# First raw-Bass version of the whole recommendation tower: embedding gathers, three CIN layers and the top MLP, with hand-placed semaphores

A Trainium2 kernel in raw Bass, reviewed for correctness before it was run.

## The reference

~~~python
import numpy as np
import jax
import jax.numpy as jnp
def _softmax(x, axis=-1):
    return jax.nn.softmax(x, axis=axis)
def _gelu(x):
    return jax.nn.gelu(x, approximate=True)
def _silu(x):
    return jax.nn.silu(x)
def _sigmoid(x):
    return jax.nn.sigmoid(x)
def _layernorm(x, axis=-1, eps=1e-05):
    m = jnp.mean(x, axis=axis, keepdims=True)
    v = jnp.var(x, axis=axis, keepdims=True)
    return (x - m) / jnp.sqrt(v + eps)
def _scatter_add(tgt, idx, src, axis=0):
    return tgt.at[idx].add(src)
def _segment_sum(src, seg, n):
    return jax.ops.segment_sum(src, seg, n)
kernel_name = 'mk_dlrm_tower_d1_rec_r8_05922e'
def setup_inputs(seed: int=0):
    np.random.seed(seed)
    _w = jnp.asarray
    def _rec_inputs():
        import jax
        import jax.numpy as jnp
        _tk = jax.random.key(seed)
        dense_ctx = jax.random.normal(jax.random.fold_in(_tk, 190), (512, 16), jnp.float32)
        ids = jnp.stack([jax.random.randint(jax.random.fold_in(_tk, 200 + f), (512,), 0, v, jnp.int32) for f, v in enumerate([125000, 125000, 125000, 12500, 12500, 12500, 125000, 12500, 125000, 12500, 1250, 12500, 125000, 1000, 12500, 125000, 12500, 125000, 125000, 125000, 125000, 125000, 125000, 125000, 1250, 1000, 1250, 1000, 1000, 12500, 12500, 1000, 1000, 1000, 1250, 1000, 1000, 1000, 12500])], axis=1)
        tbl_0 = 0.05 * jax.random.normal(jax.random.fold_in(_tk, 500 + 0), (125000, 16), jnp.float32)
        tbl_1 = 0.05 * jax.random.normal(jax.random.fold_in(_tk, 500 + 1), (125000, 16), jnp.float32)
        tbl_2 = 0.05 * jax.random.normal(jax.random.fold_in(_tk, 500 + 2), (125000, 16), jnp.float32)
        tbl_3 = 0.05 * jax.random.normal(jax.random.fold_in(_tk, 500 + 3), (12500, 16), jnp.float32)
        tbl_4 = 0.05 * jax.random.normal(jax.random.fold_in(_tk, 500 + 4), (12500, 16), jnp.float32)
        tbl_5 = 0.05 * jax.random.normal(jax.random.fold_in(_tk, 500 + 5), (12500, 16), jnp.float32)
        tbl_6 = 0.05 * jax.random.normal(jax.random.fold_in(_tk, 500 + 6), (125000, 16), jnp.float32)
        tbl_7 = 0.05 * jax.random.normal(jax.random.fold_in(_tk, 500 + 7), (12500, 16), jnp.float32)
        tbl_8 = 0.05 * jax.random.normal(jax.random.fold_in(_tk, 500 + 8), (125000, 16), jnp.float32)
        tbl_9 = 0.05 * jax.random.normal(jax.random.fold_in(_tk, 500 + 9), (12500, 16), jnp.float32)
        tbl_10 = 0.05 * jax.random.normal(jax.random.fold_in(_tk, 500 + 10), (1250, 16), jnp.float32)
        tbl_11 = 0.05 * jax.random.normal(jax.random.fold_in(_tk, 500 + 11), (12500, 16), jnp.float32)
        tbl_12 = 0.05 * jax.random.normal(jax.random.fold_in(_tk, 500 + 12), (125000, 16), jnp.float32)
        tbl_13 = 0.05 * jax.random.normal(jax.random.fold_in(_tk, 500 + 13), (1000, 16), jnp.float32)
        tbl_14 = 0.05 * jax.random.normal(jax.random.fold_in(_tk, 500 + 14), (12500, 16), jnp.float32)
        tbl_15 = 0.05 * jax.random.normal(jax.random.fold_in(_tk, 500 + 15), (125000, 16), jnp.float32)
        tbl_16 = 0.05 * jax.random.normal(jax.random.fold_in(_tk, 500 + 16), (12500, 16), jnp.float32)
        tbl_17 = 0.05 * jax.random.normal(jax.random.fold_in(_tk, 500 + 17), (125000, 16), jnp.float32)
        tbl_18 = 0.05 * jax.random.normal(jax.random.fold_in(_tk, 500 + 18), (125000, 16), jnp.float32)
        tbl_19 = 0.05 * jax.random.normal(jax.random.fold_in(_tk, 500 + 19), (125000, 16), jnp.float32)
        tbl_20 = 0.05 * jax.random.normal(jax.random.fold_in(_tk, 500 + 20), (125000, 16), jnp.float32)
        tbl_21 = 0.05 * jax.random.normal(jax.random.fold_in(_tk, 500 + 21), (125000, 16), jnp.float32)
        tbl_22 = 0.05 * jax.random.normal(jax.random.fold_in(_tk, 500 + 22), (125000, 16), jnp.float32)
        tbl_23 = 0.05 * jax.random.normal(jax.random.fold_in(_tk, 500 + 23), (125000, 16), jnp.float32)
        tbl_24 = 0.05 * jax.random.normal(jax.random.fold_in(_tk, 500 + 24), (1250, 16), jnp.float32)
        tbl_25 = 0.05 * jax.random.normal(jax.random.fold_in(_tk, 500 + 25), (1000, 16), jnp.float32)
        tbl_26 = 0.05 * jax.random.normal(jax.random.fold_in(_tk, 500 + 26), (1250, 16), jnp.float32)
        tbl_27 = 0.05 * jax.random.normal(jax.random.fold_in(_tk, 500 + 27), (1000, 16), jnp.float32)
        tbl_28 = 0.05 * jax.random.normal(jax.random.fold_in(_tk, 500 + 28), (1000, 16), jnp.float32)
        tbl_29 = 0.05 * jax.random.normal(jax.random.fold_in(_tk, 500 + 29), (12500, 16), jnp.float32)
        tbl_30 = 0.05 * jax.random.normal(jax.random.fold_in(_tk, 500 + 30), (12500, 16), jnp.float32)
        tbl_31 = 0.05 * jax.random.normal(jax.random.fold_in(_tk, 500 + 31), (1000, 16), jnp.float32)
        tbl_32 = 0.05 * jax.random.normal(jax.random.fold_in(_tk, 500 + 32), (1000, 16), jnp.float32)
        tbl_33 = 0.05 * jax.random.normal(jax.random.fold_in(_tk, 500 + 33), (1000, 16), jnp.float32)
        tbl_34 = 0.05 * jax.random.normal(jax.random.fold_in(_tk, 500 + 34), (1250, 16), jnp.float32)
        tbl_35 = 0.05 * jax.random.normal(jax.random.fold_in(_tk, 500 + 35), (1000, 16), jnp.float32)
        tbl_36 = 0.05 * jax.random.normal(jax.random.fold_in(_tk, 500 + 36), (1000, 16), jnp.float32)
        tbl_37 = 0.05 * jax.random.normal(jax.random.fold_in(_tk, 500 + 37), (1000, 16), jnp.float32)
        tbl_38 = 0.05 * jax.random.normal(jax.random.fold_in(_tk, 500 + 38), (12500, 16), jnp.float32)
        _rk = jax.random.fold_in(_tk, 7)
        W_top1 = 0.05 * jax.random.normal(jax.random.fold_in(_tk, 801), (400, 512), jnp.float32)
        W_top2 = 0.0441942 * jax.random.normal(jax.random.fold_in(_tk, 802), (512, 256), jnp.float32)
        W_top3 = 0.0625 * jax.random.normal(jax.random.fold_in(_tk, 803), (256, 1), jnp.float32)
        b_top1 = jnp.zeros((512,), jnp.float32)
        b_top2 = jnp.zeros((256,), jnp.float32)
        return (dense_ctx, ids, tbl_0, tbl_1, tbl_2, tbl_3, tbl_4, tbl_5, tbl_6, tbl_7, tbl_8, tbl_9, tbl_10, tbl_11, tbl_12, tbl_13, tbl_14, tbl_15, tbl_16, tbl_17, tbl_18, tbl_19, tbl_20, tbl_21, tbl_22, tbl_23, tbl_24, tbl_25, tbl_26, tbl_27, tbl_28, tbl_29, tbl_30, tbl_31, tbl_32, tbl_33, tbl_34, tbl_35, tbl_36, tbl_37, tbl_38, W_top1, b_top1, W_top2, b_top2, W_top3)
    dense_ctx, ids, tbl_0, tbl_1, tbl_2, tbl_3, tbl_4, tbl_5, tbl_6, tbl_7, tbl_8, tbl_9, tbl_10, tbl_11, tbl_12, tbl_13, tbl_14, tbl_15, tbl_16, tbl_17, tbl_18, tbl_19, tbl_20, tbl_21, tbl_22, tbl_23, tbl_24, tbl_25, tbl_26, tbl_27, tbl_28, tbl_29, tbl_30, tbl_31, tbl_32, tbl_33, tbl_34, tbl_35, tbl_36, tbl_37, tbl_38, W_top1, b_top1, W_top2, b_top2, W_top3 = _rec_inputs()
    def _L0_rec_setup():
        import jax, jax.numpy as jnp
        import numpy as np
        B, F0, D = (512, 39, 16)
        CIN = [128, 128, 128]
        def _cin_layer(X0, Xi, W, b):
            H = W.shape[0]
            F0_, Fi = (X0.shape[1], Xi.shape[1])
            Wr = W.reshape(H, F0_, Fi)
            return jnp.einsum('hjk,bjd,bkd->bhd', Wr, X0, Xi) + b[None, :, None]
        key = jax.random.key(seed)
        ks = jax.random.split(key, 4)
        x = jax.random.normal(ks[0], (B, F0, D), dtype=jnp.float32)
        fields = [F0] + CIN
        inp = {'embedded_features': x}
        for i in range(len(CIN)):
            cin = F0 * fields[i]
            cout = fields[i + 1]
            kw = jax.random.fold_in(ks[1], i)
            inp[f'W{i}'] = jax.random.normal(kw, (cout, cin), dtype=jnp.float32) / np.sqrt(cin)
            inp[f'b{i}'] = jnp.zeros((cout,), dtype=jnp.float32)
        return inp
    _L0_rec_all = _L0_rec_setup()
    _L0_rec_in = {k: v for k, v in _L0_rec_all.items() if k in ('W0', 'b0', 'W1', 'b1', 'W2', 'b2')}
    del _L0_rec_all
    return {'dense_ctx': dense_ctx, 'ids': ids, 'tbl_0': tbl_0, 'tbl_1': tbl_1, 'tbl_2': tbl_2, 'tbl_3': tbl_3, 'tbl_4': tbl_4, 'tbl_5': tbl_5, 'tbl_6': tbl_6, 'tbl_7': tbl_7, 'tbl_8': tbl_8, 'tbl_9': tbl_9, 'tbl_10': tbl_10, 'tbl_11': tbl_11, 'tbl_12': tbl_12, 'tbl_13': tbl_13, 'tbl_14': tbl_14, 'tbl_15': tbl_15, 'tbl_16': tbl_16, 'tbl_17': tbl_17, 'tbl_18': tbl_18, 'tbl_19': tbl_19, 'tbl_20': tbl_20, 'tbl_21': tbl_21, 'tbl_22': tbl_22, 'tbl_23': tbl_23, 'tbl_24': tbl_24, 'tbl_25': tbl_25, 'tbl_26': tbl_26, 'tbl_27': tbl_27, 'tbl_28': tbl_28, 'tbl_29': tbl_29, 'tbl_30': tbl_30, 'tbl_31': tbl_31, 'tbl_32': tbl_32, 'tbl_33': tbl_33, 'tbl_34': tbl_34, 'tbl_35': tbl_35, 'tbl_36': tbl_36, 'tbl_37': tbl_37, 'tbl_38': tbl_38, 'W_top1': W_top1, 'b_top1': b_top1, 'W_top2': W_top2, 'b_top2': b_top2, 'W_top3': W_top3, 'L0_rec_W0': _L0_rec_in['W0'], 'L0_rec_b0': _L0_rec_in['b0'], 'L0_rec_W1': _L0_rec_in['W1'], 'L0_rec_b1': _L0_rec_in['b1'], 'L0_rec_W2': _L0_rec_in['W2'], 'L0_rec_b2': _L0_rec_in['b2']}
def reference(dense_ctx, ids, tbl_0, tbl_1, tbl_2, tbl_3, tbl_4, tbl_5, tbl_6, tbl_7, tbl_8, tbl_9, tbl_10, tbl_11, tbl_12, tbl_13, tbl_14, tbl_15, tbl_16, tbl_17, tbl_18, tbl_19, tbl_20, tbl_21, tbl_22, tbl_23, tbl_24, tbl_25, tbl_26, tbl_27, tbl_28, tbl_29, tbl_30, tbl_31, tbl_32, tbl_33, tbl_34, tbl_35, tbl_36, tbl_37, tbl_38, W_top1, b_top1, W_top2, b_top2, W_top3, L0_rec_W0, L0_rec_b0, L0_rec_W1, L0_rec_b1, L0_rec_W2, L0_rec_b2):
    import jax
    import jax.numpy as jnp
    def _L0_rec_ref(embedded_features, W0, b0, W1, b1, W2, b2):
        import jax, jax.numpy as jnp
        import numpy as np
        B, F0, D = (512, 39, 16)
        CIN = [128, 128, 128]
        def _cin_layer(X0, Xi, W, b):
            H = W.shape[0]
            F0_, Fi = (X0.shape[1], Xi.shape[1])
            Wr = W.reshape(H, F0_, Fi)
            return jnp.einsum('hjk,bjd,bkd->bhd', Wr, X0, Xi) + b[None, :, None]
        X0 = embedded_features
        Ws = [(W0, b0), (W1, b1), (W2, b2)]
        Xi = X0
        res = []
        for W, b in Ws:
            Xi = _cin_layer(X0, Xi, W, b)
            res.append(Xi.sum(axis=2))
        return jnp.concatenate(res, axis=1)
    e = jnp.stack([tbl_0[ids[:, 0]], tbl_1[ids[:, 1]], tbl_2[ids[:, 2]], tbl_3[ids[:, 3]], tbl_4[ids[:, 4]], tbl_5[ids[:, 5]], tbl_6[ids[:, 6]], tbl_7[ids[:, 7]], tbl_8[ids[:, 8]], tbl_9[ids[:, 9]], tbl_10[ids[:, 10]], tbl_11[ids[:, 11]], tbl_12[ids[:, 12]], tbl_13[ids[:, 13]], tbl_14[ids[:, 14]], tbl_15[ids[:, 15]], tbl_16[ids[:, 16]], tbl_17[ids[:, 17]], tbl_18[ids[:, 18]], tbl_19[ids[:, 19]], tbl_20[ids[:, 20]], tbl_21[ids[:, 21]], tbl_22[ids[:, 22]], tbl_23[ids[:, 23]], tbl_24[ids[:, 24]], tbl_25[ids[:, 25]], tbl_26[ids[:, 26]], tbl_27[ids[:, 27]], tbl_28[ids[:, 28]], tbl_29[ids[:, 29]], tbl_30[ids[:, 30]], tbl_31[ids[:, 31]], tbl_32[ids[:, 32]], tbl_33[ids[:, 33]], tbl_34[ids[:, 34]], tbl_35[ids[:, 35]], tbl_36[ids[:, 36]], tbl_37[ids[:, 37]], tbl_38[ids[:, 38]]], axis=1)
    z = _L0_rec_ref(e, L0_rec_W0, L0_rec_b0, L0_rec_W1, L0_rec_b1, L0_rec_W2, L0_rec_b2)
    z = z.reshape(z.shape[0], -1)
    h = jnp.concatenate([z, dense_ctx], axis=1)
    h = jnp.maximum(h @ W_top1 + b_top1, 0.0)
    h = jnp.maximum(h @ W_top2 + b_top2, 0.0)
    y = h @ W_top3
    return y
_drawn_inputs = setup_inputs
def setup_inputs(seed=0):
    import zlib
    import numpy as np
    out = dict(_drawn_inputs(seed))
    spreads = {'b_top1': (0.0, 0.1),
     'b_top2': (0.0, 0.1),
     'L0_rec_b0': (0.0, 0.1),
     'L0_rec_b1': (0.0, 0.1),
     'L0_rec_b2': (0.0, 0.1)}
    factors = {'tbl_0': 8.0,
     'tbl_1': 6.311,
     'tbl_2': 5.347,
     'tbl_3': 7.092,
     'tbl_4': 8.0,
     'tbl_5': 8.0,
     'tbl_6': 8.0,
     'tbl_7': 6.921,
     'tbl_8': 8.0,
     'tbl_9': 8.0,
     'tbl_10': 8.0,
     'tbl_11': 6.361,
     'tbl_12': 8.0,
     'tbl_13': 8.0,
     'tbl_14': 4.308,
     'tbl_15': 5.997,
     'tbl_16': 8.0,
     'tbl_17': 8.0,
     'tbl_18': 8.0,
     'tbl_19': 6.028,
     'tbl_20': 7.17,
     'tbl_21': 8.0,
     'tbl_22': 8.0,
     'tbl_23': 8.0,
     'tbl_24': 8.0,
     'tbl_25': 7.184,
     'tbl_26': 5.78,
     'tbl_27': 8.0,
     'tbl_28': 8.0,
     'tbl_29': 8.0,
     'tbl_30': 6.985,
     'tbl_31': 6.124,
     'tbl_32': 8.0,
     'tbl_33': 6.159,
     'tbl_34': 8.0,
     'tbl_35': 7.858,
     'tbl_36': 8.0,
     'tbl_37': 6.918,
     'tbl_38': 8.0,
     'L0_rec_W0': 3.079}
    for name, (base, spread) in spreads.items():
        noise = np.random.default_rng([zlib.crc32(name.encode()), seed]).standard_normal(out[name].shape)
        drawn = base * np.exp(spread * noise) if base else spread * noise
        out[name] = jnp.asarray(drawn.astype(out[name].dtype))
    for name, factor in factors.items():
        out[name] = (out[name] * factor).astype(out[name].dtype)
    return out
~~~

## The kernel

A first version; none has passed the check yet.

The kernel gathers 39 embedding fields through a DRAM scratch, then runs 16 groups of four 128-row tiles as a software pipeline over all five engines. Layer 0 uses the symmetry of the field pairs. Layer 1 multiplies float32r hi/lo splits of x1 and W1 and scales the PSUM chunks on ScalarE and VectorE. Layer 2 is reduced to a per-sample matrix G, so its sum over d comes before its weights. Weight staging borrows G and the top MLP borrows `prod`; counted semaphores order everything.

~~~python
from contextlib import ExitStack
import concourse.bass as bass
from concourse import mybir
B, F, D, H = 512, 39, 16, 128
P = 128
COLS = 512
TILES_PER_GROUP = COLS // P
GROUPS = B * D // COLS
TILES = GROUPS * TILES_PER_GROUP
GB = COLS // D
TB = P // D
QUARTERS = B // P
FD = F * D
J1 = F + 1
SHIFTS = F // 2 + 1
PER_BLOCK = P // F
BLOCKS = -(-SHIFTS // PER_BLOCK)
ROWS = [F * min(PER_BLOCK, SHIFTS - PER_BLOCK * b) for b in range(BLOCKS)]
PAIRS = PER_BLOCK * F
LO = 64
STACK = LO + F
UNITS = COLS // H
CHUNKS = -(-F // UNITS)
WIDTH = [min(UNITS, F - UNITS * c) for c in range(CHUNKS)]
T_BANKS = 5
ACT_CHUNKS = [0, 1, 3, 4, 6, 7, 9]
DVE_CHUNKS = [c for c in range(CHUNKS) if c not in ACT_CHUNKS]
NA, ND = len(ACT_CHUNKS), len(DVE_CHUNKS)
RED = 4
HR = H // RED
X0_COPIES = 5
W2_SLOT = 5
W2_LOADS = -(-F // W2_SLOT)
W2_SLOTS = 3
PIECES = [(0, 2), (2, 3), (3, 4)]
TOP1, TOP2 = 512, 256
M1, M2 = TOP1 // P, TOP2 // P
SEL_AT = [8 + 3 * b for b in range(BLOCKS)]
PAIR_AT = [11 + 3 * b for b in range(BLOCKS)]
def tower_program(nc, ids, tables, dense_t, pair_a, pair_b, w1, w2, b0, b1, b2,
                  top1, top_b1, top2, top_b2, top3, select, consts, out):
    f32, f32r, i32 = mybir.dt.float32, mybir.dt.float32r, mybir.dt.int32
    ALU = mybir.AluOpType
    ACT = mybir.ActivationFunctionType
    AX = mybir.AxisListType
    ctx = ExitStack()
    with ctx:
        def sb(name, shape, dt=f32):
            return ctx.enter_context(nc.sbuf_tensor(name, shape, dt))
        def pb(name, shape):
            return ctx.enter_context(nc.psum_tensor(name, shape, f32))
        def sem(name):
            return ctx.enter_context(nc.semaphore(name))
        idx = sb("idx", [P, QUARTERS * F], i32)
        emb = sb("emb", [P, 2, FD])
        emb_dram = nc.dram_tensor("emb_scratch", (B, FD), f32, kind="Internal").ap()
        rep = sb("rep", [PAIRS, COLS])
        raw = sb("raw", [STACK, COLS])
        stack = sb("stack", [STACK, COLS], f32r)
        x0t = sb("x0t", [P, TILES_PER_GROUP, J1])
        diag = sb("diag", [P, 2, TB, J1])
        pairs = sb("pairs", [PAIRS, 2, COLS])
        x1_hi = sb("x1_hi", [P, COLS], f32r)
        x1_lo = sb("x1_lo", [P, COLS], f32r)
        prod = sb("prod", [P, 2, J1, H])
        x2 = sb("x2", [P, 2, H])
        G = sb("G", [P, J1, B])
        w1_hi = sb("w1_hi", [P, F * H], f32r)
        w1_lo = sb("w1_lo", [P, F * H], f32r)
        w2_ring = sb("w2_ring", [P, W2_SLOTS, W2_SLOT * H])
        w_pair = sb("w_pair", [PAIRS, BLOCKS, H])
        sel = sb("sel", [STACK, BLOCKS * PAIRS + J1], f32r)
        mask = sb("mask", [P, TB])
        z0 = sb("z0", [P, B])
        z2 = sb("z2", [P, B])
        dense = sb("dense", [D, B])
        bias = sb("bias", [P, 2 + M1 + M2])
        bias16 = sb("bias16", [P, 2])
        w3 = sb("w3", [P, M2])
        y = sb("y", [1, B])
        flat_g = G[:, :, :].rearrange("p j b -> p (j b)")
        w1_raw = flat_g[:, 0:F * H]
        at = F * H
        pair_a_raw = flat_g[0:PAIRS, at:at + BLOCKS * H]
        at += BLOCKS * H
        pair_b_raw = flat_g[0:PAIRS, at:at + BLOCKS * H]
        at += BLOCKS * H
        sel_raw = flat_g[0:STACK, at:at + BLOCKS * PAIRS + J1]
        flat_p = prod[:, :, :, :].rearrange("p a j h -> p (a j h)")
        wt1 = flat_p[:, 0:4 * TOP1].rearrange("p (c n) -> p c n", c=4)
        wt2 = flat_p[:, 4 * TOP1:4 * TOP1 + M1 * TOP2].rearrange("p (c n) -> p c n", c=M1)
        at = 4 * TOP1 + M1 * TOP2
        h1 = flat_p[:, at:at + M1 * B].rearrange("p (c n) -> p c n", c=M1)
        at += M1 * B
        h2 = flat_p[:, at:at + M2 * B].rearrange("p (c n) -> p c n", c=M2)
        t_bank = [pb(f"t_bank{i}", [P, COLS]) for i in range(T_BANKS)]
        sel_bank = pb("sel_bank", [P, COLS])
        x1_bank = pb("x1_bank", [P, COLS])
        small_bank = pb("small_bank", [P, COLS])
        g_psum = small_bank[:, 0:TB * J1].rearrange("p (b j) -> p b j", b=TB)
        x0t_psum = small_bank[:, TB * J1:TB * J1 + J1]
        ids_loaded = sem("ids_loaded")
        w_loaded = sem("w_loaded")
        small_loaded = sem("small_loaded")
        zeroed = sem("zeroed")
        gathered = [sem(f"gathered{q}") for q in range(QUARTERS)]
        emb_stored = [sem(f"emb_stored{q}") for q in range(QUARTERS)]
        w_split_hi = sem("w_split_hi")
        w_split_lo = sem("w_split_lo")
        sel_ready = sem("sel_ready")
        wpair_ready = sem("wpair_ready")
        x0_loaded = sem("x0_loaded")
        stack_hi = sem("stack_hi")
        stack_lo = sem("stack_lo")
        x0t_mm = sem("x0t_mm")
        x0t_ready = sem("x0t_ready")
        sel_mm = sem("sel_mm")
        pair_ready = sem("pair_ready")
        pair_mm = sem("pair_mm")
        x1_hi_ready = sem("x1_hi_ready")
        x1_lo_ready = sem("x1_lo_ready")
        z0_ready = sem("z0_ready")
        t_mm = sem("t_mm")
        act_scaled = sem("act_scaled")
        dve_scaled = sem("dve_scaled")
        summed = sem("summed")
        diag_ready = sem("diag_ready")
        g_mm = sem("g_mm")
        g_copied = sem("g_copied")
        w2_loaded = [sem(f"w2_loaded{i}") for i in range(W2_SLOTS)]
        w2_used = sem("w2_used")
        z2_mm = sem("z2_mm")
        z_ready = sem("z_ready")
        top_loaded = sem("top_loaded")
        top_mm = sem("top_mm")
        h_ready = sem("h_ready")
        y_ready = sem("y_ready")
        y_stored = sem("y_stored")
        block = ctx.enter_context(nc.Block())
        def scaled_before(t, c):
            tile, chunk = (t, c - T_BANKS) if c >= T_BANKS else (t - 1, c - T_BANKS + CHUNKS)
            if chunk in ACT_CHUNKS:
                return act_scaled, tile * NA + (ACT_CHUNKS.index(chunk) + 1)
            return dve_scaled, tile * ND + (DVE_CHUNKS.index(chunk) + 1)
        @block.sync
        def _(sp):
            sp.dma_start(idx[:, :].rearrange("p (q f) -> p q f", q=QUARTERS),
                         ids.rearrange("(q p) f -> p q f", p=P)).then_inc(ids_loaded, 16)
            sp.dma_start(sel_raw, select).then_inc(w_loaded, 16)
            sp.dma_start(pair_a_raw, pair_a).then_inc(w_loaded, 16)
            sp.dma_start(pair_b_raw, pair_b).then_inc(w_loaded, 16)
            sp.dma_start(w1_raw, w1).then_inc(w_loaded, 16)
            for slot in range(2):
                sp.dma_start(prod[:, slot, F, :], b1.to_broadcast([P, H])).then_inc(small_loaded, 16)
            sp.dma_start(mask[:, :], consts).then_inc(small_loaded, 16)
            sp.dma_start(bias[:, 0:1], b0).then_inc(small_loaded, 16)
            sp.dma_start(bias[:, 1:2], b2).then_inc(small_loaded, 16)
            sp.dma_start(bias[:, 2:2 + M1], top_b1).then_inc(small_loaded, 16)
            sp.dma_start(bias[:, 2 + M1:], top_b2).then_inc(small_loaded, 16)
            sp.dma_start(w3[:, :], top3).then_inc(small_loaded, 16)
            sp.dma_start(dense[:, :], dense_t).then_inc(small_loaded, 16)
            for i in range(W2_SLOTS):
                sp.dma_start(w2_ring[:, i, :], w2[:, i * W2_SLOT * H:(i + 1) * W2_SLOT * H]).then_inc(w2_loaded[i], 16)
            sp.wait_ge(zeroed, 1)
            def load_x0(g):
                src = emb_dram[bass.ds(g * GB, GB), :].rearrange("b (f d) -> f b d", d=D)
                for dst, row in ((rep, 0), (rep, F), (rep, 2 * F), (raw, 0), (raw, LO)):
                    sp.dma_start(dst[row:row + F, :].rearrange("f (b d) -> f b d", d=D), src).then_inc(x0_loaded, 16)
            for q in range(QUARTERS):
                sp.wait_ge(emb_stored[q], 16)
                with sp.Fori(0, GROUPS // QUARTERS) as i:
                    g = i + q * (GROUPS // QUARTERS)
                    sp.wait_ge(pair_ready, g * BLOCKS)
                    sp.wait_ge(stack_lo, g)
                    load_x0(g)
            sp.wait_ge(summed, TILES * RED)
            for c in range(3):
                sp.dma_start(wt1[:, c, :], top1[c * P:(c + 1) * P, :]).then_inc(top_loaded, 16)
            sp.dma_start(wt1[0:D, 3, :], top1[3 * P:3 * P + D, :]).then_inc(top_loaded, 16)
            sp.dma_start(wt2, top2.rearrange("(c p) n -> p c n", p=P)).then_inc(top_loaded, 16)
            for i in range(W2_SLOTS, W2_LOADS):
                n = min(W2_SLOT, F - i * W2_SLOT)
                sp.wait_ge(w2_used, i - W2_SLOTS + 1)
                sp.dma_start(w2_ring[:, i % W2_SLOTS, 0:n * H],
                             w2[:, i * W2_SLOT * H:(i * W2_SLOT + n) * H]).then_inc(w2_loaded[i % W2_SLOTS], 16)
            sp.wait_ge(y_ready, 1)
            sp.dma_start(out.rearrange("b o -> o b"), y[:, :]).then_inc(y_stored, 16)
            sp.wait_ge(y_stored, 16)
        @block.gpsimd
        def _(pool):
            pool.memset(raw[:, :], 0.0).then_inc(zeroed, 1)
            pool.memset(x0t[:, :, :], 1.0).then_inc(zeroed, 1)
            pool.wait_ge(ids_loaded, 16)
            def gather(q, f):
                if q >= 2 and f == 0:
                    pool.wait_ge(emb_stored[q - 2], 16)
                pool.indirect_dma_start(
                    out=emb[:, q % 2, f * D:(f + 1) * D], out_offset=None, in_=tables[f],
                    in_offset=bass.IndirectOffsetOnAxis(ap=idx[:, q * F + f:q * F + f + 1], axis=0),
                ).then_inc(gathered[q], 16)
            def store(q):
                pool.wait_ge(gathered[q], 16 * F)
                pool.dma_start(emb_dram[q * P:(q + 1) * P, :], emb[:, q % 2, :]).then_inc(emb_stored[q], 16)
            def diagonal(t, slot, first):
                pool.wait_ge(x0t_ready, t + 1)
                if not first:
                    pool.wait_ge(g_mm, t - 1)
                pool.tensor_tensor(
                    diag[:, slot % 2, :, :],
                    x0t[:, slot:slot + 1, :].to_broadcast([P, TB, J1]),
                    mask[:, :].unsqueeze(2).to_broadcast([P, TB, J1]), ALU.mult).then_inc(diag_ready, 1)
            for f in range(F):
                gather(0, f)
            store(0)
            pool.wait_ge(small_loaded, 16 * 9)
            per_quarter = TILES // QUARTERS
            share = -(-F // (per_quarter - 1))
            for q in range(QUARTERS - 1):
                for i in range(per_quarter):
                    for f in range(i * share, min((i + 1) * share, F)):
                        gather(q + 1, f)
                    if i * share < F <= (i + 1) * share:
                        store(q + 1)
                    t = q * per_quarter + i
                    diagonal(t, t % TILES_PER_GROUP, t < 2)
            with pool.Fori(GROUPS - GROUPS // QUARTERS, GROUPS) as g:
                for s in range(TILES_PER_GROUP):
                    diagonal(g * TILES_PER_GROUP + s, s, False)
        @block.tensor
        def _(pe):
            def select_pairs(g, b):
                if b == 0:
                    pe.wait_ge(stack_lo, g + 1)
                if not (b == 0 and isinstance(g, int) and g == 0):
                    pe.wait_ge(pair_ready, g * BLOCKS + b)
                pe.matmul(sel_bank[0:ROWS[b], :], sel[:, b * PAIRS:b * PAIRS + ROWS[b]], stack[:, :],
                          start=True, stop=True).then_inc(sel_mm, 1)
            def pair_product(g, b):
                pe.wait_ge(pair_ready, g * BLOCKS + (b + 1))
                if b == 0 and not (isinstance(g, int) and g == 0):
                    pe.wait_ge(x1_lo_ready, g * len(PIECES))
                    pe.wait_ge(z0_ready, g)
                pe.matmul(x1_bank[:, :], w_pair[0:ROWS[b], b, :], pairs[0:ROWS[b], b % 2, :],
                          start=b == 0, stop=b == BLOCKS - 1).then_inc(pair_mm, 1)
            def transpose_x0(g, s):
                if s == 0:
                    pe.wait_ge(stack_lo, g + 1)
                if not (s == 0 and isinstance(g, int) and g == 0):
                    pe.wait_ge(x0t_ready, g * TILES_PER_GROUP + s)
                pe.matmul(x0t_psum, stack[:, s * P:(s + 1) * P], sel[:, BLOCKS * PAIRS:],
                          start=True, stop=True).then_inc(x0t_mm, 1)
            def g_product(t, slot):
                pe.wait_ge(summed, (t + 1) * RED)
                pe.wait_ge(diag_ready, t + 1)
                if not (isinstance(t, int) and t == 0):
                    pe.wait_ge(g_copied, t)
                pe.matmul(small_bank[:, 0:TB * J1], x2[:, slot % 2, :],
                          diag[:, slot % 2, :, :].rearrange("p b j -> p (b j)"),
                          start=True, stop=True).then_inc(g_mm, 1)
            def t_chunk(t, s, c, first_tile):
                if not (first_tile and c < T_BANKS):
                    pe.wait_ge(*scaled_before(t, c))
                cols = slice(c * COLS, c * COLS + WIDTH[c] * H)
                acc = t_bank[c % T_BANKS][:, 0:WIDTH[c] * H]
                hi, lo = x1_hi[:, s * P:(s + 1) * P], x1_lo[:, s * P:(s + 1) * P]
                pe.matmul(acc, hi, w1_hi[:, cols], start=True, stop=False)
                pe.matmul(acc, hi, w1_lo[:, cols], start=False, stop=False)
                pe.matmul(acc, lo, w1_hi[:, cols], start=False, stop=True).then_inc(t_mm, 1)
            def group(g, first=False, last=False):
                for s in range(TILES_PER_GROUP):
                    t = g * TILES_PER_GROUP + s
                    piece = 0 if s < 2 else s - 1
                    pe.wait_ge(x1_lo_ready, g * len(PIECES) + (piece + 1))
                    for c in range(CHUNKS):
                        p = s * CHUNKS + c
                        t_chunk(t, s, c, first and s == 0)
                        if p == 2:
                            transpose_x0(g, TILES_PER_GROUP - 1)
                        if c == 3 and not (first and s < 2):
                            g_product(t - 2, s)
                        if not last:
                            if c == 6 and s > 0:
                                transpose_x0(g + 1, s - 1)
                            if p in SEL_AT:
                                select_pairs(g + 1, SEL_AT.index(p))
                            if p in PAIR_AT:
                                pair_product(g + 1, PAIR_AT.index(p))
            pe.wait_ge(sel_ready, 1)
            pe.wait_ge(wpair_ready, 1)
            for b in range(BLOCKS):
                select_pairs(0, b)
                if b < TILES_PER_GROUP - 1:
                    transpose_x0(0, b)
                if b > 0:
                    pair_product(0, b - 1)
            pair_product(0, BLOCKS - 1)
            pe.wait_ge(w_split_lo, 1)
            group(0, first=True)
            with pe.Fori(1, GROUPS - 1) as g:
                group(g)
            group(GROUPS - 1, last=True)
            g_product(TILES - 2, 0)
            g_product(TILES - 1, 1)
            pe.wait_ge(g_copied, TILES)
            for j in range(F):
                i, k = j // W2_SLOT, j % W2_SLOT
                if k == 0:
                    pe.wait_ge(w2_loaded[i % W2_SLOTS], 16 * (i // W2_SLOTS + 1))
                mm = pe.matmul(t_bank[0][:, :], w2_ring[:, i % W2_SLOTS, k * H:(k + 1) * H], G[:, j, :],
                               start=j == 0, stop=j == F - 1)
                if k == W2_SLOT - 1 or j == F - 1:
                    mm.then_inc(w2_used, 1)
            pe.wait_ge(top_loaded, 16 * 5)
            pe.wait_ge(z_ready, 1)
            feats = [z0[:, :], G[:, F, :], dense[:, :], z2[:, :]]
            weights = [(0, P), (1, P), (3, D), (2, P)]
            for m in range(M1):
                for n in range(3):
                    w, k = weights[n]
                    pe.matmul(t_bank[1 + m][:, :], wt1[0:k, w, m * P:(m + 1) * P], feats[n],
                              start=n == 0, stop=False)
            pe.wait_ge(z_ready, 2)
            for m in range(M1):
                pe.matmul(t_bank[1 + m][:, :], wt1[:, 2, m * P:(m + 1) * P], feats[3],
                          start=False, stop=True).then_inc(top_mm, 1)
            for m in range(M2):
                for c in range(M1):
                    pe.wait_ge(h_ready, c + 1)
                    mm = pe.matmul((sel_bank, x1_bank)[m][:, :], wt2[:, c, m * P:(m + 1) * P], h1[:, c, :],
                                   start=c == 0, stop=c == M1 - 1)
                mm.then_inc(top_mm, 1)
            for m in range(M2):
                pe.wait_ge(h_ready, M1 + m + 1)
                mm = pe.matmul(small_bank[0:1, :], w3[:, m:m + 1], h2[:, m, :], start=m == 0, stop=m == M2 - 1)
            mm.then_inc(top_mm, 1)
        @block.scalar
        def _(act):
            def copy_x0t(g, s, first):
                t = g * TILES_PER_GROUP + s
                act.wait_ge(x0t_mm, t + 1)
                if not first:
                    prev = t - TILES_PER_GROUP
                    act.wait_ge(act_scaled, (prev + 1) * NA)
                    act.wait_ge(dve_scaled, (prev + 1) * ND)
                    act.wait_ge(diag_ready, prev + 1)
                act.activation(x0t[:, s, 0:F], x0t_psum[:, 0:F], ACT.Copy).then_inc(x0t_ready, 1)
            def split_x0_hi(g, first):
                act.wait_ge(x0_loaded, (g + 1) * (16 * X0_COPIES))
                if not first:
                    act.wait_ge(x0t_mm, g * TILES_PER_GROUP)
                    act.wait_ge(sel_mm, g * BLOCKS)
                act.activation(stack[:, :], raw[:, :], ACT.Copy).then_inc(stack_hi, 1)
            def split_x1_hi(g, i, first):
                a, b = PIECES[i]
                if i == 0:
                    act.wait_ge(pair_mm, (g + 1) * BLOCKS)
                if not first:
                    act.wait_ge(t_mm, (g - 1) * (TILES_PER_GROUP * CHUNKS) + b * CHUNKS)
                act.activation(x1_hi[:, a * P:b * P], x1_bank[:, a * P:b * P], ACT.Identity,
                               bias=bias[:, 0:1]).then_inc(x1_hi_ready, 1)
            def copy_g(t, g, s):
                act.wait_ge(g_mm, t + 1)
                act.activation(G[:, :, bass.ds(g * GB + s * TB, TB)].rearrange("p j b -> p b j"),
                               g_psum, ACT.Copy).then_inc(g_copied, 1)
            def scale_chunk(t, s, c, first):
                act.wait_ge(t_mm, t * CHUNKS + (c + 1))
                if c == ACT_CHUNKS[0]:
                    act.wait_ge(x0t_ready, t + 1)
                    if not (first and s < 2):
                        act.wait_ge(summed, (t - 1) * RED)
                for u in range(WIDTH[c]):
                    j = c * UNITS + u
                    last = act.activation(prod[:, s % 2, j, :], t_bank[c % T_BANKS][:, u * H:(u + 1) * H],
                                          ACT.Copy, scale=x0t[:, s, j:j + 1])
                last.then_inc(act_scaled, 1)
            def group(g, first=False, last=False):
                for s in range(TILES_PER_GROUP):
                    t = g * TILES_PER_GROUP + s
                    for c in ACT_CHUNKS:
                        scale_chunk(t, s, c, first)
                        if s == 0 and c == 0:
                            split_x1_hi(g, 2, first)
                        if s == 0 and c == 1:
                            copy_x0t(g, TILES_PER_GROUP - 1, first)
                        if c == 4 and not (first and s < 2):
                            copy_g(t - 2, g if s >= 2 else g - 1, (s - 2) % TILES_PER_GROUP)
                        if not last:
                            if s == 0 and c == 3:
                                split_x0_hi(g + 1, False)
                            if s > 0 and c == 7:
                                copy_x0t(g + 1, s - 1, False)
                            if s == 3 and c == 0:
                                split_x1_hi(g + 1, 0, False)
                            if s == 3 and c == 1:
                                split_x1_hi(g + 1, 1, False)
            act.wait_ge(w_loaded, 16 * 4)
            act.activation(sel[:, :], sel_raw, ACT.Copy).then_inc(sel_ready, 1)
            act.activation(w1_hi[:, :], w1_raw, ACT.Copy).then_inc(w_split_hi, 1)
            act.wait_ge(zeroed, 2)
            act.wait_ge(small_loaded, 16 * 9)
            split_x0_hi(0, True)
            for s in range(TILES_PER_GROUP - 1):
                copy_x0t(0, s, True)
            split_x1_hi(0, 0, True)
            split_x1_hi(0, 1, True)
            group(0, first=True)
            with act.Fori(1, GROUPS - 1) as g:
                group(g)
            group(GROUPS - 1, last=True)
            copy_g(TILES - 2, GROUPS - 1, 2)
            copy_g(TILES - 1, GROUPS - 1, 3)
            act.wait_ge(w2_used, W2_LOADS)
            act.activation(z2[:, :], t_bank[0][:, :], ACT.Identity, bias=bias16[:, 1:2]).then_inc(z_ready, 1)
            for m in range(M1):
                act.wait_ge(top_mm, m + 1)
                act.activation(h1[:, m, :], t_bank[1 + m][:, :], ACT.Relu, bias=bias[:, 2 + m:3 + m]).then_inc(h_ready, 1)
            for m in range(M2):
                act.wait_ge(top_mm, M1 + m + 1)
                act.activation(h2[:, m, :], (sel_bank, x1_bank)[m][:, :], ACT.Relu,
                               bias=bias[:, 2 + M1 + m:3 + M1 + m]).then_inc(h_ready, 1)
            act.wait_ge(top_mm, M1 + M2 + 1)
            act.activation(y[:, :], small_bank[0:1, :], ACT.Copy).then_inc(y_ready, 1)
        @block.vector
        def _(dve):
            def split_x0_lo(g):
                dve.wait_ge(stack_hi, g + 1)
                dve.tensor_tensor(stack[LO:STACK, :], raw[LO:STACK, :], stack[LO:STACK, :],
                                  ALU.subtract).then_inc(stack_lo, 1)
            def form_pairs(g, b, first):
                dve.wait_ge(sel_mm, g * BLOCKS + (b + 1))
                if not (first and b < 2):
                    dve.wait_ge(pair_mm, g * BLOCKS + max(b - 1, 0))
                dve.tensor_tensor(pairs[0:ROWS[b], b % 2, :], sel_bank[0:ROWS[b], :], rep[0:ROWS[b], :],
                                  ALU.mult).then_inc(pair_ready, 1)
            def split_x1_lo(g, i):
                a, b = PIECES[i]
                dve.wait_ge(x1_hi_ready, g * len(PIECES) + (i + 1))
                dve.scalar_tensor_tensor(out=x1_lo[:, a * P:b * P], in0=x1_bank[:, a * P:b * P],
                                         scalar=bias[:, 0:1], in1=x1_hi[:, a * P:b * P],
                                         op0=ALU.add, op1=ALU.subtract).then_inc(x1_lo_ready, 1)
            def sum_z0(g):
                dve.wait_ge(pair_mm, (g + 1) * BLOCKS)
                dve.tensor_reduce(z0[:, bass.ds(g * GB, GB)],
                                  x1_bank[:, :].rearrange("p (b d) -> p b d", d=D), AX.X, ALU.add)\
                   .then_inc(z0_ready, 1)
            def scale_chunk(t, s, c, first):
                dve.wait_ge(t_mm, t * CHUNKS + (c + 1))
                if c == DVE_CHUNKS[0]:
                    dve.wait_ge(x0t_ready, t + 1)
                    if not (first and s < 2):
                        dve.wait_ge(summed, (t - 1) * RED)
                j, n = c * UNITS, WIDTH[c]
                dve.tensor_tensor(prod[:, s % 2, j:j + n, :],
                                  t_bank[c % T_BANKS][:, 0:n * H].rearrange("p (j h) -> p j h", h=H),
                                  x0t[:, s, j:j + n].unsqueeze(2).to_broadcast([P, n, H]),
                                  ALU.mult).then_inc(dve_scaled, 1)
            def sum_over_j(t, slot, i, first):
                if i == 0:
                    dve.wait_ge(act_scaled, (t + 1) * NA)
                    dve.wait_ge(dve_scaled, (t + 1) * ND)
                    if not first:
                        dve.wait_ge(g_mm, t - 1)
                h = slice(i * HR, (i + 1) * HR)
                dve.tensor_reduce(x2[:, slot % 2, h], prod[:, slot % 2, :, h].rearrange("p j h -> p h j"),
                                  AX.X, ALU.add).then_inc(summed, 1)
            def group(g, first=False, last=False):
                for s in range(TILES_PER_GROUP):
                    t = g * TILES_PER_GROUP + s
                    for c in range(CHUNKS):
                        p = s * CHUNKS + c
                        if c in DVE_CHUNKS:
                            scale_chunk(t, s, c, first)
                        if not last:
                            if p in SEL_AT:
                                form_pairs(g + 1, SEL_AT.index(p), False)
                            if p == 5:
                                split_x0_lo(g + 1)
                            if p == 32:
                                split_x1_lo(g + 1, 0)
                            if p == 33:
                                split_x1_lo(g + 1, 1)
                            if p == 35:
                                sum_z0(g + 1)
                        if p == 2:
                            split_x1_lo(g, 2)
                        if c in (3, 5, 6, 8) and not (first and s == 0):
                            sum_over_j(t - 1, s + 1, (3, 5, 6, 8).index(c), first and s < 3)
            dve.wait_ge(w_loaded, 16 * 4)
            dve.tensor_tensor(w_pair[:, :, :].rearrange("p c h -> p (c h)"), pair_a_raw, pair_b_raw,
                              ALU.add).then_inc(wpair_ready, 1)
            dve.wait_ge(w_split_hi, 1)
            dve.tensor_tensor(w1_lo[:, :], w1_raw, w1_hi[:, :], ALU.subtract).then_inc(w_split_lo, 1)
            dve.wait_ge(small_loaded, 16 * 9)
            dve.tensor_scalar(bias16[:, :], bias[:, 0:2], float(D), None, ALU.mult).then_inc(zeroed, 1)
            split_x0_lo(0)
            for b in range(BLOCKS):
                form_pairs(0, b, True)
            split_x1_lo(0, 0)
            split_x1_lo(0, 1)
            sum_z0(0)
            group(0, first=True)
            with dve.Fori(1, GROUPS - 1) as g:
                group(g)
            group(GROUPS - 1, last=True)
            for i in range(RED):
                sum_over_j(TILES - 1, 1, i, False)
            dve.wait_ge(zeroed, 3)
            dve.wait_ge(z0_ready, GROUPS)
            dve.tensor_scalar(z0[:, :], z0[:, :], bias16[:, 0:1], None, ALU.add).then_inc(z_ready, 1)
def kernel(**inputs):
    import numpy as np
    import concourse.bacc as _bacc
    from concourse.bass_utils import run_bass_kernel_spmd as _run
    w0 = np.asarray(inputs["L0_rec_W0"]).reshape(H, F, F)
    zero = np.zeros((F, H), w0.dtype)
    def shifted(w, first):
        wide = np.concatenate([w, w], axis=1).reshape(F * 2 * F, H)
        rows = [wide[s:s + (F - 1) * (2 * F + 1) + 1:2 * F + 1] for s in range(SHIFTS)]
        if not first:
            rows[0] = zero
        rows += [zero] * (BLOCKS * PER_BLOCK - SHIFTS)
        return np.ascontiguousarray(np.stack(rows).reshape(BLOCKS, PAIRS, H).transpose(1, 0, 2)).reshape(PAIRS, BLOCKS * H)
    def by_k(w):
        return np.ascontiguousarray(np.asarray(w).reshape(H, F, H).transpose(2, 1, 0)).reshape(H, F * H)
    select = np.zeros((STACK, BLOCKS * PAIRS + J1), np.float32)
    for row in (0, LO):
        for s in range(SHIFTS):
            for j in range(F):
                select[row + (j + s) % F, s * F + j] = 1.0
        for j in range(F):
            select[row + j, BLOCKS * PAIRS + j] = 1.0
    same = np.zeros((P, TB), np.float32)
    for p in range(P):
        same[p, p // D] = 1.0
    arrays = {
        "ids": np.ascontiguousarray(inputs["ids"]),
        "dense_t": np.ascontiguousarray(np.asarray(inputs["dense_ctx"]).T),
        "pair_a": shifted(w0.transpose(1, 2, 0), True),
        "pair_b": shifted(w0.transpose(2, 1, 0), False),
        "w1": by_k(inputs["L0_rec_W1"]),
        "w2": by_k(inputs["L0_rec_W2"]),
        "b0": np.asarray(inputs["L0_rec_b0"]).reshape(H, 1),
        "b1": np.asarray(inputs["L0_rec_b1"]).reshape(1, H),
        "b2": np.asarray(inputs["L0_rec_b2"]).reshape(H, 1),
        "top1": np.ascontiguousarray(inputs["W_top1"]),
        "top_b1": np.ascontiguousarray(np.asarray(inputs["b_top1"]).reshape(M1, P).T),
        "top2": np.ascontiguousarray(inputs["W_top2"]),
        "top_b2": np.ascontiguousarray(np.asarray(inputs["b_top2"]).reshape(M2, P).T),
        "top3": np.ascontiguousarray(np.asarray(inputs["W_top3"]).reshape(M2, P).T),
        "select": select,
        "consts": same,
    }
    for f in range(F):
        arrays[f"tbl_{f}"] = np.ascontiguousarray(inputs[f"tbl_{f}"])
    nc = _bacc.Bacc("TRN2", target_bir_lowering=False, num_devices=1)
    aps = {n: nc.dram_tensor(f"in_{n}", a.shape, mybir.dt.from_np(a.dtype), kind="ExternalInput").ap()
           for n, a in arrays.items()}
    out = nc.dram_tensor("out_y", (B, 1), mybir.dt.float32, kind="ExternalOutput").ap()
    tables = [aps.pop(f"tbl_{f}") for f in range(F)]
    tower_program(nc, tables=tables, out=out, **aps)
    r = _run(nc, [{f"in_{n}": a for n, a in arrays.items()}], core_ids=[0])
    return r.results[0]["out_y"]
~~~

## The check

The check is the build for the chip, then a run in the instruction-level simulator with its race detector on. The run must end, and the outputs must be finite and agree with the reference within bounds. The ways it can end:

A. it passes
B. a data race: two accesses to the same memory (SBUF, PSUM or DRAM) that nothing orders, a PSUM bank conflict among them
C. a semaphore race: a wait that different increments can meet, or an increment or clear that is not ordered with a wait and can change what the wait sees
D. deadlock or hang: instructions wait on each other for ever, whether the build finds the cycle, the simulator stops, or the run times out
E. NaN or inf turns up in an output or on the way
F. wrong values: finite, but they differ from the reference by more than the check allows
G. a read of memory that was never written or still holds another tile's data, or an access out of bounds
H. the build refuses the kernel: no space, an operand or instruction that the hardware rules do not allow, or a check of the builder such as low-precision accumulation
I. the chip stops the program with an error

## The review, before the run

**Space.** SBUF adds up to about 209,960 bytes per partition against roughly 212,992 usable. PSUM uses 5+1+1+1 = 8 banks. The views fit: 7,643 of 20,480 columns in G, 6,144 of 10,240 in `prod`.

**Algebra.** The 20 cyclic shifts of 39 fields give 780 pairs, each once. `w_pair` adds both orders, and `shifted` zeroes the second copy at shift 0. Column 39 of `x0t` is 1.0, so `G[:, F, :]` is z1. Row F of `prod` carries b1. The select matmul adds hi and lo rows, and rows 39 to 63 of `raw` are zeroed. Safe.

**Counts, safe.**
- `small_loaded`: 9 DMAs, wait 144. `w_loaded`: 4, wait 64. `top_loaded`: 5, wait 80.
- `w2_used`: j = 4, 9, …, 34 and 38 give 8.
- `x0_loaded`: 80 per group. The next five loads are issued only after `stack_lo`, which follows the wait on the previous 80.

**Buffers, safe.**
- `pairs`: `pair_mm >= 7g + max(b-1, 0)` covers both slots.
- `stack`: rewritten after `x0t_mm` and `sel_mm`.
- `x0t`: rewritten after both scalers and `diag_ready`.
- `prod`: reused after `summed >= 4(t-1)`.
- `x1_bank`: rewritten after `x1_lo_ready` and `z0_ready`.
- `t_bank`: the owner from `scaled_before` is right for all ten chunks.
- G staging: its last read precedes `w_split_lo`, then PE, `g_mm` and `copy_g`.

**Deadlock.** `store(q+1)` comes after `diagonal(16q+11)`, which needs `g_mm >= 16q+10`. PE gives that in tile 16q+11, before ScalarE needs the new rows in tile 16q+12. VectorE at p=8+3b waits for PE at the same p, while PE needs only earlier VectorE work. No cycle found.

**Least trust: semaphores that two engines increment.**

`zeroed` receives +1 from `pool.memset(raw…)`, +1 from `pool.memset(x0t…)` and +1 from VectorE's `bias16` instruction. SP waits `sp.wait_ge(zeroed, 1)`, meaning the `raw` memset. ScalarE waits `act.wait_ge(zeroed, 2)`, meaning both memsets.

VectorE reaches its increment after `w_loaded`, `w_split_hi` and `small_loaded`. SP issues those loads before its own wait, and nothing on that path comes from GpSimd. So the VectorE increment is ordered neither with the memsets nor after SP's wait. A value of 1 can be {raw} or {bias16}; a value of 2 can be {raw, x0t} or {raw, bias16}. The memsets are expected to win in time, but no code line forces it. Only `dve.wait_ge(zeroed, 3)` has a unique meaning.

`z_ready` repeats the pattern. ScalarE increments it for z2 and VectorE for z0. PE takes `pe.wait_ge(z_ready, 1)` as leave to read z0. VectorE's z0 update comes after its last `summed`, and nothing orders it before ScalarE's z2 increment. A checker that asks which increments can meet a wait should object. `zeroed` comes first, before any group runs. Separate semaphores would close both.

**Second risk: PSUM banks.** `small_bank` holds `g_psum` (columns 0–319) and `x0t_psum` (320–359). In tile s=0, PE issues `transpose_x0(g, 3)` at p=2 and `g_product` at c=3. That product does not wait for ScalarE's `copy_x0t(g, 3)`. Likewise `transpose_x0(g+1, s-1)` at c=6 does not wait for `copy_g(t-2)`.

The columns differ but the bank and quadrants are the same. The Trainium skill's PSUM page says that such accesses on two engines collide, read against read included. By that rule `x1_bank` is also exposed: `split_x1_hi(0, 1)` on ScalarE can overlap `split_x1_lo(0, 0)` on VectorE. These come after the `bias16` increment, so a checker that reports as it goes meets `zeroed` first.

**Same engine.** The RAW places on ScalarE and VectorE carry waits: `x0t_ready` on ScalarE, `dve_scaled`, `z0_ready` and `zeroed` 3 on VectorE.

**Numerics.** Three float32r products per chunk drop only lo×lo. The other products are fp32.

A 8%, B 26%, C 47%, D 3%, E 1%, F 4%, G 2%, H 8%, I 1%

Forecast: C.

## The result

The version failed with a semaphore race.

~~~text
SemaphoreRace: DVE (I-2478) increments semaphore 103:zeroed from 2 to 3 and is not ordered after SP (I-70)'s wait for it >= 1, which can be met by Pool (I-189) (incremented it to 1) and also by this update: on hardware the wait may pass after either.
~~~

## The repair

A later version passed the same check. Against the failing version:

~~~diff
--- before.py
+++ after.py
@@ -60,6 +60,7 @@
         x0t = sb("x0t", [P, TILES_PER_GROUP, J1])
         diag = sb("diag", [P, 2, TB, J1])
         pairs = sb("pairs", [PAIRS, 2, COLS])
+        x1 = sb("x1", [P, COLS])
         x1_hi = sb("x1_hi", [P, COLS], f32r)
         x1_lo = sb("x1_lo", [P, COLS], f32r)
         prod = sb("prod", [P, 2, J1, H])
@@ -75,7 +76,7 @@
         z2 = sb("z2", [P, B])
         dense = sb("dense", [D, B])
         bias = sb("bias", [P, 2 + M1 + M2])
-        bias16 = sb("bias16", [P, 2])
+        bias16 = sb("bias16", [P, 1])
         w3 = sb("w3", [P, M2])
         y = sb("y", [1, B])
         flat_g = G[:, :, :].rearrange("p j b -> p (j b)")
@@ -102,7 +103,9 @@
         ids_loaded = sem("ids_loaded")
         w_loaded = sem("w_loaded")
         small_loaded = sem("small_loaded")
-        zeroed = sem("zeroed")
+        raw_zeroed = sem("raw_zeroed")
+        ones_set = sem("ones_set")
+        bias16_ready = sem("bias16_ready")
         gathered = [sem(f"gathered{q}") for q in range(QUARTERS)]
         emb_stored = [sem(f"emb_stored{q}") for q in range(QUARTERS)]
         w_split_hi = sem("w_split_hi")
@@ -117,6 +120,7 @@
         sel_mm = sem("sel_mm")
         pair_ready = sem("pair_ready")
         pair_mm = sem("pair_mm")
+        x1_ready = sem("x1_ready")
         x1_hi_ready = sem("x1_hi_ready")
         x1_lo_ready = sem("x1_lo_ready")
         z0_ready = sem("z0_ready")
@@ -129,8 +133,7 @@
         g_copied = sem("g_copied")
         w2_loaded = [sem(f"w2_loaded{i}") for i in range(W2_SLOTS)]
         w2_used = sem("w2_used")
-        z2_mm = sem("z2_mm")
-        z_ready = sem("z_ready")
+        z2_ready = sem("z2_ready")
         top_loaded = sem("top_loaded")
         top_mm = sem("top_mm")
         h_ready = sem("h_ready")
@@ -161,7 +164,7 @@
             sp.dma_start(dense[:, :], dense_t).then_inc(small_loaded, 16)
             for i in range(W2_SLOTS):
                 sp.dma_start(w2_ring[:, i, :], w2[:, i * W2_SLOT * H:(i + 1) * W2_SLOT * H]).then_inc(w2_loaded[i], 16)
-            sp.wait_ge(zeroed, 1)
+            sp.wait_ge(raw_zeroed, 1)
             def load_x0(g):
                 src = emb_dram[bass.ds(g * GB, GB), :].rearrange("b (f d) -> f b d", d=D)
                 for dst, row in ((rep, 0), (rep, F), (rep, 2 * F), (raw, 0), (raw, LO)):
@@ -188,8 +191,8 @@
             sp.wait_ge(y_stored, 16)
         @block.gpsimd
         def _(pool):
-            pool.memset(raw[:, :], 0.0).then_inc(zeroed, 1)
-            pool.memset(x0t[:, :, :], 1.0).then_inc(zeroed, 1)
+            pool.memset(raw[:, :], 0.0).then_inc(raw_zeroed, 1)
+            pool.memset(x0t[:, :, :], 1.0).then_inc(ones_set, 1)
             pool.wait_ge(ids_loaded, 16)
             def gather(q, f):
                 if q >= 2 and f == 0:
@@ -238,20 +241,22 @@
             def pair_product(g, b):
                 pe.wait_ge(pair_ready, g * BLOCKS + (b + 1))
                 if b == 0 and not (isinstance(g, int) and g == 0):
-                    pe.wait_ge(x1_lo_ready, g * len(PIECES))
-                    pe.wait_ge(z0_ready, g)
+                    pe.wait_ge(x1_ready, g)
                 pe.matmul(x1_bank[:, :], w_pair[0:ROWS[b], b, :], pairs[0:ROWS[b], b % 2, :],
                           start=b == 0, stop=b == BLOCKS - 1).then_inc(pair_mm, 1)
-            def transpose_x0(g, s):
+            def transpose_x0(g, s, copied=None):
                 if s == 0:
                     pe.wait_ge(stack_lo, g + 1)
                 if not (s == 0 and isinstance(g, int) and g == 0):
                     pe.wait_ge(x0t_ready, g * TILES_PER_GROUP + s)
+                if copied is not None:
+                    pe.wait_ge(g_copied, copied)
                 pe.matmul(x0t_psum, stack[:, s * P:(s + 1) * P], sel[:, BLOCKS * PAIRS:],
                           start=True, stop=True).then_inc(x0t_mm, 1)
-            def g_product(t, slot):
+            def g_product(t, slot, transposed):
                 pe.wait_ge(summed, (t + 1) * RED)
                 pe.wait_ge(diag_ready, t + 1)
+                pe.wait_ge(x0t_ready, transposed)
                 if not (isinstance(t, int) and t == 0):
                     pe.wait_ge(g_copied, t)
                 pe.matmul(small_bank[:, 0:TB * J1], x2[:, slot % 2, :],
@@ -275,12 +280,13 @@
                         p = s * CHUNKS + c
                         t_chunk(t, s, c, first and s == 0)
                         if p == 2:
-                            transpose_x0(g, TILES_PER_GROUP - 1)
-                        if c == 3 and not (first and s < 2):
-                            g_product(t - 2, s)
+                            transpose_x0(g, TILES_PER_GROUP - 1, None if first else t - 2)
+                        if c == 5 and not (first and s < 2):
+                            ahead = 0 if last else max(s - 1, 0)
+                            g_product(t - 2, s, (g + 1) * TILES_PER_GROUP + ahead)
                         if not last:
-                            if c == 6 and s > 0:
-                                transpose_x0(g + 1, s - 1)
+                            if c == 8 and s > 0:
+                                transpose_x0(g + 1, s - 1, None if first and s < 2 else t - 1)
                             if p in SEL_AT:
                                 select_pairs(g + 1, SEL_AT.index(p))
                             if p in PAIR_AT:
@@ -299,8 +305,8 @@
             with pe.Fori(1, GROUPS - 1) as g:
                 group(g)
             group(GROUPS - 1, last=True)
-            g_product(TILES - 2, 0)
-            g_product(TILES - 1, 1)
+            g_product(TILES - 2, 0, TILES)
+            g_product(TILES - 1, 1, TILES)
             pe.wait_ge(g_copied, TILES)
             for j in range(F):
                 i, k = j // W2_SLOT, j % W2_SLOT
@@ -311,7 +317,7 @@
                 if k == W2_SLOT - 1 or j == F - 1:
                     mm.then_inc(w2_used, 1)
             pe.wait_ge(top_loaded, 16 * 5)
-            pe.wait_ge(z_ready, 1)
+            pe.wait_ge(z0_ready, GROUPS)
             feats = [z0[:, :], G[:, F, :], dense[:, :], z2[:, :]]
             weights = [(0, P), (1, P), (3, D), (2, P)]
             for m in range(M1):
@@ -319,7 +325,7 @@
                     w, k = weights[n]
                     pe.matmul(t_bank[1 + m][:, :], wt1[0:k, w, m * P:(m + 1) * P], feats[n],
                               start=n == 0, stop=False)
-            pe.wait_ge(z_ready, 2)
+            pe.wait_ge(z2_ready, 1)
             for m in range(M1):
                 pe.matmul(t_bank[1 + m][:, :], wt1[:, 2, m * P:(m + 1) * P], feats[3],
                           start=False, stop=True).then_inc(top_mm, 1)
@@ -350,14 +356,18 @@
                     act.wait_ge(x0t_mm, g * TILES_PER_GROUP)
                     act.wait_ge(sel_mm, g * BLOCKS)
                 act.activation(stack[:, :], raw[:, :], ACT.Copy).then_inc(stack_hi, 1)
+            def bias_x1(g, first):
+                act.wait_ge(pair_mm, (g + 1) * BLOCKS)
+                if not first:
+                    act.wait_ge(x1_lo_ready, g * len(PIECES))
+                    act.wait_ge(z0_ready, g)
+                act.activation(x1[:, :], x1_bank[:, :], ACT.Identity, bias=bias[:, 0:1]).then_inc(x1_ready, 1)
             def split_x1_hi(g, i, first):
                 a, b = PIECES[i]
-                if i == 0:
-                    act.wait_ge(pair_mm, (g + 1) * BLOCKS)
+                act.wait_ge(x1_ready, g + 1)
                 if not first:
                     act.wait_ge(t_mm, (g - 1) * (TILES_PER_GROUP * CHUNKS) + b * CHUNKS)
-                act.activation(x1_hi[:, a * P:b * P], x1_bank[:, a * P:b * P], ACT.Identity,
-                               bias=bias[:, 0:1]).then_inc(x1_hi_ready, 1)
+                act.activation(x1_hi[:, a * P:b * P], x1[:, a * P:b * P], ACT.Copy).then_inc(x1_hi_ready, 1)
             def copy_g(t, g, s):
                 act.wait_ge(g_mm, t + 1)
                 act.activation(G[:, :, bass.ds(g * GB + s * TB, TB)].rearrange("p j b -> p b j"),
@@ -380,27 +390,29 @@
                         scale_chunk(t, s, c, first)
                         if s == 0 and c == 0:
                             split_x1_hi(g, 2, first)
-                        if s == 0 and c == 1:
+                        if s == 0 and c == 3:
                             copy_x0t(g, TILES_PER_GROUP - 1, first)
-                        if c == 4 and not (first and s < 2):
+                        if c == 6 and not (first and s < 2):
                             copy_g(t - 2, g if s >= 2 else g - 1, (s - 2) % TILES_PER_GROUP)
                         if not last:
-                            if s == 0 and c == 3:
+                            if s == 0 and c == 4:
                                 split_x0_hi(g + 1, False)
-                            if s > 0 and c == 7:
+                            if s > 0 and c == 9:
                                 copy_x0t(g + 1, s - 1, False)
                             if s == 3 and c == 0:
+                                bias_x1(g + 1, False)
                                 split_x1_hi(g + 1, 0, False)
                             if s == 3 and c == 1:
                                 split_x1_hi(g + 1, 1, False)
             act.wait_ge(w_loaded, 16 * 4)
             act.activation(sel[:, :], sel_raw, ACT.Copy).then_inc(sel_ready, 1)
             act.activation(w1_hi[:, :], w1_raw, ACT.Copy).then_inc(w_split_hi, 1)
-            act.wait_ge(zeroed, 2)
+            act.wait_ge(ones_set, 1)
             act.wait_ge(small_loaded, 16 * 9)
             split_x0_hi(0, True)
             for s in range(TILES_PER_GROUP - 1):
                 copy_x0t(0, s, True)
+            bias_x1(0, True)
             split_x1_hi(0, 0, True)
             split_x1_hi(0, 1, True)
             group(0, first=True)
@@ -409,8 +421,9 @@
             group(GROUPS - 1, last=True)
             copy_g(TILES - 2, GROUPS - 1, 2)
             copy_g(TILES - 1, GROUPS - 1, 3)
+            act.wait_ge(bias16_ready, 1)
             act.wait_ge(w2_used, W2_LOADS)
-            act.activation(z2[:, :], t_bank[0][:, :], ACT.Identity, bias=bias16[:, 1:2]).then_inc(z_ready, 1)
+            act.activation(z2[:, :], t_bank[0][:, :], ACT.Identity, bias=bias16[:, 0:1]).then_inc(z2_ready, 1)
             for m in range(M1):
                 act.wait_ge(top_mm, m + 1)
                 act.activation(h1[:, m, :], t_bank[1 + m][:, :], ACT.Relu, bias=bias[:, 2 + m:3 + m]).then_inc(h_ready, 1)
@@ -435,13 +448,12 @@
             def split_x1_lo(g, i):
                 a, b = PIECES[i]
                 dve.wait_ge(x1_hi_ready, g * len(PIECES) + (i + 1))
-                dve.scalar_tensor_tensor(out=x1_lo[:, a * P:b * P], in0=x1_bank[:, a * P:b * P],
-                                         scalar=bias[:, 0:1], in1=x1_hi[:, a * P:b * P],
-                                         op0=ALU.add, op1=ALU.subtract).then_inc(x1_lo_ready, 1)
+                dve.tensor_tensor(x1_lo[:, a * P:b * P], x1[:, a * P:b * P], x1_hi[:, a * P:b * P],
+                                  ALU.subtract).then_inc(x1_lo_ready, 1)
             def sum_z0(g):
-                dve.wait_ge(pair_mm, (g + 1) * BLOCKS)
+                dve.wait_ge(x1_ready, g + 1)
                 dve.tensor_reduce(z0[:, bass.ds(g * GB, GB)],
-                                  x1_bank[:, :].rearrange("p (b d) -> p b d", d=D), AX.X, ALU.add)\
+                                  x1[:, :].rearrange("p (b d) -> p b d", d=D), AX.X, ALU.add)\
                    .then_inc(z0_ready, 1)
             def scale_chunk(t, s, c, first):
                 dve.wait_ge(t_mm, t * CHUNKS + (c + 1))
@@ -491,7 +503,7 @@
             dve.wait_ge(w_split_hi, 1)
             dve.tensor_tensor(w1_lo[:, :], w1_raw, w1_hi[:, :], ALU.subtract).then_inc(w_split_lo, 1)
             dve.wait_ge(small_loaded, 16 * 9)
-            dve.tensor_scalar(bias16[:, :], bias[:, 0:2], float(D), None, ALU.mult).then_inc(zeroed, 1)
+            dve.tensor_scalar(bias16[:, :], bias[:, 1:2], float(D), None, ALU.mult).then_inc(bias16_ready, 1)
             split_x0_lo(0)
             for b in range(BLOCKS):
                 form_pairs(0, b, True)
@@ -504,9 +516,6 @@
             group(GROUPS - 1, last=True)
             for i in range(RED):
                 sum_over_j(TILES - 1, 1, i, False)
-            dve.wait_ge(zeroed, 3)
-            dve.wait_ge(z0_ready, GROUPS)
-            dve.tensor_scalar(z0[:, :], z0[:, :], bias16[:, 0:1], None, ALU.add).then_inc(z_ready, 1)
 def kernel(**inputs):
     import numpy as np
     import concourse.bacc as _bacc
~~~

## Why

**The lines.** Three instructions increment the one semaphore `zeroed`:
- `pool.memset(raw[:, :], 0.0).then_inc(zeroed, 1)`
- `pool.memset(x0t[:, :, :], 1.0).then_inc(zeroed, 1)`
- on VectorE, `dve.tensor_scalar(bias16[:, :], bias[:, 0:2], float(D), None, ALU.mult).then_inc(zeroed, 1)`

Three waits read it: `sp.wait_ge(zeroed, 1)`, `act.wait_ge(zeroed, 2)` and `dve.wait_ge(zeroed, 3)`. The first is meant as "`raw` is zeroed", but a count does not say who made it.

**How the message arises.** Each instruction in the message has only one match in the code. The VectorE update is the `bias16` line, the SP wait is `sp.wait_ge(zeroed, 1)`, and the Pool update to 1 is the `raw` memset. In the simulated order the memsets made 1 and 2, and VectorE made 3.

VectorE reaches its increment after `w_loaded`, `w_split_hi` and `small_loaded`. The loads behind `w_loaded` and `small_loaded` are issued by SP above its own wait. `w_split_hi` comes from ScalarE, above `act.wait_ge(zeroed, 2)`. So no edge leads from SP's wait to VectorE's increment, nor from the memsets to it. VectorE could have made the first 1, and the wait would have passed with `raw` not yet zeroed. ScalarE's wait for 2 has the same weakness, since {raw, bias16} also makes 2. The message names only SP's wait.

**What removes it.** The repair splits `zeroed` into `raw_zeroed`, `ones_set` and `bias16_ready`, each with one increment and one wait. A wait for 1 then has only one instruction that can meet it. This cures the ambiguity rather than hiding it.

Of the three new semaphores, ScalarE waits only for `ones_set` before reading `raw`. That is sound because it also waits for `x0_loaded`, whose DMAs SP issues after `sp.wait_ge(raw_zeroed, 1)`.

**A second case of the same kind.** `z_ready` took one increment from ScalarE (z2) and one from VectorE (z0), while PE read 1 as "z0 is final". The repair adds `b0` in `bias_x1`, so the sum over d already holds the bias and the final z0 instruction disappears. PE waits for `z0_ready` at `GROUPS`, and `z2_ready` has one increment. The printed message does not cover `z_ready`, so whether the checker would have stopped there next is not shown.

**What has nothing to do with the message.** The `transposed` and `copied` waits order PE's writes to `small_bank` against ScalarE's reads of the same bank. Steps on both engines were also moved to later chunks. The new `x1` tile also leaves ScalarE as the only reader of `x1_bank`. By the Trainium skill's PSUM page those overlaps are collisions. No run shown reports one; the message of the failing run is about `zeroed` alone.

A smaller change aimed at the printed message is to give the `bias16` increment its own semaphore and point the VectorE wait at it (not run alone). The evidence does not settle whether that alone would pass.

## On a chip

Harm from this wait is possible but unlikely: if VectorE counted first, SP could go on with `raw` not yet zeroed, yet its loads still wait for `emb_stored[0]`, whose store Pool issues after both memsets and 39 gathers. That path does not strictly close the gap, since the Trainium skill's GPSIMD Engine Reference says a later Pool instruction is not held until all cores finish the earlier one. The rest is read from the code; no chip run is shown.

## The review in hindsight

The review was right, in letter and in place. The deciding step was listing every incrementer of `zeroed` and then asking what VectorE waits for first: "SP issues those loads before its own wait, and nothing on that path comes from GpSimd." That is the missing order the tool reported. It also put `zeroed` ahead of the PSUM overlaps by noting that these come after the `bias16` increment.

Two small flaws remain. "The other products are fp32" is wrong for the select and transpose matmuls, because `stack` and `sel` are declared `f32r`; this does not touch the forecast. The review also did not follow SP past its wait to `emb_stored`, which would have shown how much the ambiguity could cost in practice.

## What to carry to other kernels

For each semaphore, list every instruction that increments it and, for each wait, every set of increments that can reach the value. If engines that are not ordered with each other both count on it, a value below the total of all increments need not name one event, however sure the timing looks. Give each event its own semaphore, or order the later increment after the earlier wait. Setup and final phases deserve this check too, since one-off signals are easily pooled there.
